# A change to a kernel

A Trainium2 kernel in raw Bass. Each change is traced through the code before it is run; then its result is given, and at the end why.

## The inputs

From the reference program:

~~~python
kernel_name = 'mk_flamingo_gated_d2_seqx_r8_8e7300'
~~~

The reference program's inputs, by name, type and shape:

~~~text
x: float32 [64, 64, 128]
ctx_1024: float32 [64, 64, 128]
g_xattn: float32 [2]
g_ffn: float32 [2]
L0_xattn_Wq: float32 [128, 128]
L0_xattn_bq: float32 [128]
L0_xattn_Wk: float32 [128, 128]
L0_xattn_bk: float32 [128]
L0_xattn_Wv: float32 [128, 128]
L0_xattn_bv: float32 [128]
L0_xattn_Wff: float32 [128, 128]
L0_xattn_bff: float32 [128]
L0_ffn_W_up: float32 [64, 1024]
L0_ffn_A_up: float32 [64, 64, 32]
L0_ffn_B_up: float32 [64, 64, 32]
L0_ffn_scale_up: float32 [1]
L0_ffn_bias_up: float32 [4096]
L0_ffn_W_down: float32 [64, 4096]
L0_ffn_A_down: float32 [64, 32, 64]
L0_ffn_B_down: float32 [64, 32, 64]
L0_ffn_scale_down: float32 [1]
L0_ffn_bias_down: float32 [1024]
L1_xattn_Wq: float32 [128, 128]
L1_xattn_bq: float32 [128]
L1_xattn_Wk: float32 [128, 128]
L1_xattn_bk: float32 [128]
L1_xattn_Wv: float32 [128, 128]
L1_xattn_bv: float32 [128]
L1_ffn_Wg: float32 [4, 128]
L1_ffn_bg: float32 [4]
L1_ffn_Wi: float32 [512, 128]
L1_ffn_Wo: float32 [128, 512]
L1_ffn_A: float32 [4, 4, 128]
L1_ffn_B: float32 [4, 512, 4]
~~~

## The kernel

This version passes the check below. Parts that the changes do not touch are left out, as marked.

~~~python
from contextlib import ExitStack
import concourse.bass as bass
from concourse import mybir
F32 = mybir.dt.float32
BF16 = mybir.dt.bfloat16
U32 = mybir.dt.uint32
I32 = mybir.dt.int32
ALU = mybir.AluOpType
ACT = mybir.ActivationFunctionType
AX_X = mybir.AxisListType.X
ROWS, D = 4096, 128
TILES = ROWS // 128
CHUNK = 4
W = CHUNK * D
CHUNKS = TILES // CHUNK
EXPERTS = 64
EPS = 1e-5
NEWTON = 3
KEEP_UP, KEEP_UP2, KEEP_DOWN, KEEP_DOWN2 = 24, 16, 36, 16
KEEP_TAIL = 12
SCALE = float(D) ** -0.5
HIDDEN, FC = 512, 4
LORA_E, LORA_R = 4, 4
LR = LORA_E * LORA_R
PROJ = LORA_E + LR
def spread(ap, axis, n):
    u = ap.unsqueeze(axis)
    shape = list(u.shape)
    shape[axis] = n
    return u.broadcast_to(shape)
def flamingo_kernel(nc, x_in, ctx_in, consts, gates, rows, cols, attn_w, w_up_router, w_down_router,
                    a_up, b_up, a_down, b_down, bias_up, bias_down, wi_t, wo_t, wg_a, lora_b, out):
    with ExitStack() as ctx:
        def sb(name, n, dt=F32, p=128):
            return ctx.enter_context(nc.sbuf_tensor(name, [p, n], dt))
        def sem(name):
            return ctx.enter_context(nc.semaphore(name))
        banks = ctx.enter_context(nc.psum_tensor("banks", [128, 8, 512], F32))
        x_res = sb("x_res", TILES * D)
# ... lines 40 to 49 left out
        w_att = sb("w_att", 7 * 128)
# ... lines 51 to 61 left out
        newton = sb("newton", 8 * CHUNK)
# ... lines 63 to 86 left out
        def step_buf(region, at, n, k):
            return region[:, at + (k % n) * W:at + (k % n) * W + W]
        def ctx_ring(L, k):
            return step_buf(region_h, 4096, 4, k) if L == 0 else step_buf(region_t, 2048, 4, k)
        A = region_a
# ... lines 92 to 132 left out
        H = region_h
# ... lines 134 to 165 left out
        consts_in, weights_in, small_in = sem("consts_in"), sem("weights_in"), sem("small_in")
        up_raw_in, down_raw_in, router_in = sem("up_raw_in"), sem("down_raw_in"), sem("router_in")
        lora_in, wd_in = sem("lora_in"), sem("wd_in")
        x_in_sem = [sem(f"x_in_{k}") for k in range(CHUNKS)]
# ... lines 170 to 172 left out
        att = [{n: sem(f"att{L}_{n}") for n in names} for L in range(2)]
# ... lines 174 to 193 left out
                  "o_pe y ratio_w ratio_pe ratio h").split()
        ff = {n: sem(f"ff_{n}") for n in fnames}
        stored = sem("stored")
        dve_step, pool_step = sem("dve_step"), sem("pool_step")
        block = ctx.enter_context(nc.Block())
        def here(k):
            return 0 <= k < CHUNKS
        ATT_STEPS = [range(CHUNKS + 5), range(CHUNKS + 3)]
        FF_STEPS = range(CHUNKS + 3)
        UP_CASTS = {2: (0,), 3: (1,), 4: (2,), 8: (3,), 9: (4,), 10: (5,), 11: (6,), 12: (7,)}
        UP_RESTS = {3: (0,), 4: (1,), 9: (2,), 11: (3,)}
        ATT1_EARLY = {3: 0, 6: 1}
        SPLIT = 8
        def split_cast(act, n, raw, hm, lo):
            tb, stage = ((0, 0), (1, 0), (0, 1), (0, 2), (1, 1), (1, 2), (0, 3), (1, 3))[n]
            src = raw[:, tb * 2048:(tb + 1) * 2048]
            if stage == 1:
                act.wait_ge(split_pool, tb + 1)
            if stage == 3:
                act.wait_ge(split_pool, tb + 3)
            dst, part = ((hm[tb], slice(0, 128)), (hm[tb], slice(64, 128)), (lo[tb], slice(0, 64)),
                         (lo[tb], slice(0, 64)))[stage]
            act.activation(dst[part, :], src[part, :], ACT.Copy).then_inc(split_act, 1)
        def split_rest(pool, n, raw, hm, lo):
            tb, part = n % 2, slice(0, 128) if n < 2 else slice(0, 64)
            src = raw[part, tb * 2048:(tb + 1) * 2048]
            pool.wait_ge(split_act, (1, 2, 4, 6)[n])
            pool.tensor_tensor(src, src, (hm if n < 2 else lo)[tb][part, :], ALU.subtract
                               ).then_inc(split_pool, 1)
        def x_blocks(t):
            return (x_bd(t).rearrange("p (n x g i) -> p n x g i", n=4, x=2, g=4),
                    xT[:, t * 128:(t + 1) * 128].rearrange("p (n i) -> p n i", n=4))
        def inverse_std(eng, link, scratch, n, ks, home, done, used):
            w = CHUNK * len(ks)
            m = mv[:, 16 * (n % 2):16 * (n % 2) + 2 * w].rearrange("p (t c) -> p t c", c=2)
            var, half = scratch[:, 0:w], scratch[:, 2 * CHUNK:2 * CHUNK + w]
            y = rstd[:, home:home + w]
            if used:
                eng.wait_ge(*used)
            link(eng.tensor_scalar(var, m[:, :, 1], EPS, None, ALU.add))
            link(eng.tensor_scalar(y.bitcast(I32), var.bitcast(I32), -0.5, float(0x5F3759DF), ALU.mult, ALU.add))
            for i in range(NEWTON):
                link(eng.tensor_tensor(half, y, y, ALU.mult))
                link(eng.tensor_tensor(half, half, var, ALU.mult))
                link(eng.tensor_scalar(half, half, -0.5, 1.5, ALU.mult, ALU.add))
                link(eng.tensor_tensor(y, half, y, ALU.mult))
            link(eng.tensor_tensor(half, m[:, :, 0], y, ALU.mult))
            link(eng.tensor_scalar(shift[:, home:home + w], half, -1.0, None, ALU.mult))
            eng.nop().then_inc(done, 1)
        M_ON_VECTOR = (6, 7)
        def q_out(L, k, eng):
            S = att[L]
            eng.wait_ge(S["q_pe"], k + 1)
            if k >= 2:
                eng.wait_ge(S["s_pe"], k - 1)
            if L == 0:
                eng.tensor_scalar(qT_s(L, k), banks[:, 3, :], bq[L], None, ALU.add).then_inc(S["q"], 1)
            else:
                eng.activation(qT_s(L, k), banks[:, 3, :], ACT.Identity, bias=bq[L]).then_inc(S["q"], 1)
        def linker(eng, step_sem):
            count = [0]
            def link(ins):
                count[0] += 1
                ins.then_inc(step_sem, 1)
                eng.wait_ge(step_sem, count[0])
            return link
        @block.sync
        def _(sp):
            sp.dma_start(x_res[:, 0:W].rearrange("p (t d) -> p t d", t=CHUNK),
                         x_in[0:CHUNK].rearrange("t p d -> p t d")).then_inc(x_in_sem[0], 16)
            sp.dma_start(const[:, :], consts).then_inc(consts_in, 16)
            sp.dma_start(ctx_ring(0, 0).rearrange("p (t d) -> p t d", t=CHUNK),
                         ctx_in[0:CHUNK].rearrange("t p d -> p t d")).then_inc(ctx_in_sem[0], 16)
            sp.dma_start(w_att[:, :], attn_w).then_inc(weights_in, 16)
            sp.dma_start(gate[:, :], gates.broadcast_to([128, 6])).then_inc(small_in, 16)
            sp.dma_start(row_c[:, :], rows.broadcast_to([128, 260])).then_inc(small_in, 16)
            sp.dma_start(col_c[:, :], cols).then_inc(small_in, 16)
            for k in range(1, CHUNKS):
                for i in range(k, k + 1) if k < 4 else range(4, CHUNKS) if k == 4 else ():
                    sp.dma_start(x_res[:, i * W:(i + 1) * W].rearrange("p (t d) -> p t d", t=CHUNK),
                                 x_in[i * CHUNK:(i + 1) * CHUNK].rearrange("t p d -> p t d")
                                 ).then_inc(x_in_sem[i], 16)
                if k >= 4:
                    sp.wait_ge(att[0]["u_pe"], k - 3)
                sp.dma_start(ctx_ring(0, k).rearrange("p (t d) -> p t d", t=CHUNK),
                             ctx_in[k * CHUNK:(k + 1) * CHUNK].rearrange("t p d -> p t d")
                             ).then_inc(ctx_in_sem[k % 4], 16)
                if k == 2:
                    for tb, table in enumerate((b_up, a_up)):
                        for half in range(2):
                            sp.dma_start(raw_up[64 * half:64 * half + 64, tb * 2048:tb * 2048 + 2048],
                                         table).then_inc(up_raw_in, 16)
                if k == 3:
                    sp.dma_start(wu, w_up_router).then_inc(router_in, 16)
                    for half in range(2):
                        sp.dma_start(bup[64 * half:64 * half + 64, :], bias_up).then_inc(router_in, 16)
                    sp.dma_start(bias_rows[:, :], bias_down).then_inc(router_in, 16)
            sp.wait_ge(g_pe, 32)
            for tb, table in enumerate((a_down, b_down)):
                for half in range(2):
                    sp.dma_start(raw_dn[64 * half:64 * half + 64, tb * 2048:tb * 2048 + 2048],
                                 table).then_inc(down_raw_in, 16)
            sp.wait_ge(s2_pe, TILES // 2)
            for half in range(2):
                sp.dma_start(wd_bd[64 * half:64 * half + 64, :].rearrange("p (j x e) -> p j x e", j=64, x=2)[:, :, half, :],
                             w_down_router).then_inc(wd_in, 16)
            sp.wait_ge(split_act, SPLIT + 6)
            for k in range(CHUNKS):
                if k >= 4:
                    sp.wait_ge(att[1]["u_pe"], k - 3)
                sp.dma_start(ctx_ring(1, k).rearrange("p (t d) -> p t d", t=CHUNK),
                             ctx_in[k * CHUNK:(k + 1) * CHUNK].rearrange("t p d -> p t d")
                             ).then_inc(ctx_in_sem[k % 4], 16)
                if k == 3:
                    sp.wait_ge(d1_pe, TILES)
                    sp.dma_start(wi_s, wi_t).then_inc(lora_in, 16)
                    sp.dma_start(wo_s, wo_t).then_inc(lora_in, 16)
                    sp.dma_start(wga_s, wg_a).then_inc(lora_in, 16)
                    for i in range(6):
                        sp.dma_start(lb_raw[i * LR:(i + 1) * LR, :], lora_b).then_inc(lora_in, 16)
            for k in range(CHUNKS):
                sp.wait_ge(ff["y"], k + 1)
                sp.dma_start(out[k * CHUNK:(k + 1) * CHUNK].rearrange("t p d -> p t d"),
                             x_res[:, k * W:(k + 1) * W].rearrange("p (t d) -> p t d", t=CHUNK)
                             ).then_inc(stored, 16)
            sp.wait_ge(stored, 16 * CHUNKS)
        @block.gpsimd
        def _(pool):
            link = linker(pool, pool_step)
            chains = [0]
            def rstd_chain(ks, home, done, used):
                chains[0] += 1
                pool.wait_ge(mv_ready, chains[0])
                inverse_std(pool, link, newton[:, 0:4 * CHUNK], chains[0] - 1, ks, home, done, used)
            def pair_chain(p, S, before):
                used = (S["ln"], 2 * p - 2) if p >= 2 else (before["ln"], 2 * p + 6) if before else None
                rstd_chain((2 * p, 2 * p + 1), 2 * CHUNK * (p % 2), S["stats"], used)
            def lora_factors(n):
                pick = lambda c: sel[:, c:c + 1].broadcast_to([96, HIDDEN])
                if n == 0:
                    pool.wait_ge(lora_in, 16 * 9)
                    link(pool.tensor_copy(lb_hi, lb_raw))
                elif n == 1:
                    link(pool.tensor_tensor(lb_raw, lb_raw, lb_hi, ALU.subtract))
                elif n == 2:
                    link(pool.tensor_copy(lb_mid, lb_raw))
                elif n == 3:
                    link(pool.tensor_tensor(lb_raw, lb_raw, lb_mid, ALU.subtract))
                    link(pool.tensor_tensor(lb_hi, lb_hi, pick(0), ALU.mult))
                elif n == 4:
                    link(pool.tensor_tensor(lb_mid, lb_mid, pick(1), ALU.mult))
                    link(pool.tensor_tensor(lb_part, lb_raw, pick(2), ALU.mult))
                elif n == 5:
                    link(pool.tensor_tensor(lb_part, lb_part, lb_mid, ALU.add))
                    pool.tensor_tensor(lb_part, lb_part, lb_hi, ALU.add).then_inc(ff["lb"], 1)
                    pool.wait_ge(ff["lb"], 1)
            def attention_step(L, j):
                S, before = att[L], att[0] if L else None
                if L == 0 and j == 0:
                    chains[0] += 1
                    pool.wait_ge(bias_ready, 2)
                if j % 2 == 0 and here(j + 2) and (L, j) != (1, 0):
                    pair_chain(j // 2 + 1, S, before)
                k = j
                if here(k):
                    pool.wait_ge(S["ln"], k + 1)
                    xk = x_res[:, k * W:(k + 1) * W].rearrange("p (t d) -> p t d", t=CHUNK)
                    pool.tensor_tensor(xk, xk, spread(bias_x[:, L * 128:(L + 1) * 128], 1, CHUNK),
                                       ALU.add).then_inc(S["xb"], 1)
                    pool.wait_ge(S["xb"], k + 1)
                k = j - 3
                if k in M_ON_VECTOR and L == 0:
                    chains[0] += 1
                elif here(k) and L == 0:
                    rstd_chain((k,), CHUNK * (4 + k % 2), m_stats, (m_ln, k - 1) if k >= 2 else None)
                elif L == 1 and j in (6, 7):
                    pair_chain(j - 6, ff, att[1])
                if L == 1 and 3 <= j < 9:
                    lora_factors(j - 3)
                for n in UP_RESTS.get(j, ()) if L == 0 else ():
                    split_rest(pool, n, raw_up, up_hm, up_lo)
                    pool.wait_ge(split_pool, n + 1)
            for tb in range(2):
                link(pool.memset(up_lo[tb][64:128, :], 0.0))
            pool.memset(region_r[:, :], 0.0).then_inc(tables_up, 1)
            pool.wait_ge(tables_up, 1)
# ... lines 380 to 407 left out
            for part in range(3):
                pool.wait_ge(xbd_ready if part == 0 else s2_pe, TILES)
                v = dn_part[part].rearrange("p (m x i) -> p m x i", m=64, x=2)
                link(pool.memset(v[0:64, :, 1, :], 0.0))
# ... lines 412 to 415 left out
            def ff_step(j):
                k = j - 2
                if here(k):
                    for fc in range(FC):
                        part = slice(fc * W, (fc + 1) * W)
                        pool.wait_ge(ff["h2"], FC * k + fc + 1)
                        pool.wait_ge(ff["h1"], FC * k + fc + 1)
                        if k >= 2 and fc == 0:
                            pool.wait_ge(ff["o_pe"], k - 1)
                        pool.tensor_tensor(h_s(k)[:, part], h1_s[:, part], h2_s[:, part], ALU.add).then_inc(ff["h"], 1)
                if j % 2 == 0 and here(j + 4):
                    pair_chain(j // 2 + 2, ff, att[1])
            for t in range(TILES):
                if t in (16, 24):
                    pair_chain((t - 16) // 8, att[1], att[0])
                pool.wait_ge(y_rows, t + 1)
                xt = x_res[:, t * 128:(t + 1) * 128]
                pool.tensor_tensor(xt, xt, y_r(t), ALU.add).then_inc(x2, 1)
                if t - 24 in ATT1_EARLY:
                    attention_step(1, ATT1_EARLY[t - 24])
            for j in ATT_STEPS[1]:
                if j >= len(ATT1_EARLY):
                    attention_step(1, j)
                if j == CHUNKS:
                    ff_step(0)
                if j == CHUNKS + 1:
                    ff_step(1)
            for j in FF_STEPS[2:]:
                ff_step(j)
        @block.scalar
        def _(act):
            def copy(dst, src):
                return act.activation(dst, src, ACT.Copy)
            act.wait_ge(small_in, 48)
            act.activation(tgate[:, :], gate[:, 0:4], ACT.Tanh).then_inc(gates_ready, 1)
            def normalise(dst, k, pairs, stats_sem, done_sem):
                act.wait_ge(stats_sem, k // 2 + 1 if pairs else k + 1)
                for i in range(CHUNK):
                    j = CHUNK * (k % 4 if pairs else 4 + k % 2) + i
                    ins = act.activation(dst[:, i * D:(i + 1) * D], x_res[:, k * W + i * D:k * W + (i + 1) * D],
                                         ACT.Identity, bias=shift[:, j:j + 1], scale=rstd[:, j:j + 1])
                ins.then_inc(done_sem, 1)
            def attention_step(L, j):
                S = att[L]
                if j == 0:
                    if L == 1:
                        act.wait_ge(db_pe, 32)
                    normalise(ln_s(L, 0), 0, True, S["stats"], S["ln"])
                k = j - 3
                if here(k):
                    act.wait_ge(S["pt_pe"], k + 1)
                    if k >= 2:
                        act.wait_ge(S["u_pe"], k - 1)
                    copy(pT_s(L, k), banks[:, 5, :]).then_inc(S["pt"], 1)
                k = j
                if here(k):
                    act.wait_ge(S["ctxT_pe"], k + 1)
                    if k >= 2:
                        act.wait_ge(S["k_pe"], k - 1)
                    copy(ctxT_s(L, k), banks[:, 0, :]).then_inc(S["ctxT"], 1)
                k = j - 2
                if here(k):
                    act.wait_ge(S["sm"], k + 1)
                    if k >= 2:
                        act.wait_ge(S["pt_pe"], k - 1)
                        act.wait_ge(S["x"], k - 1)
                    for i in range(CHUNK):
                        j2 = (k % 2) * CHUNK + i
                        ins = act.activation(prob_s(L, k)[:, i * D:(i + 1) * D], sm_s(L, k)[:, i * D:(i + 1) * D],
                                             ACT.Exp, bias=negm[:, j2:j2 + 1], scale=SCALE,
                                             accum_out=rsum[:, j2:j2 + 1])
                    ins.then_inc(S["prob"], 1)
                k = j - 1
                if here(k):
                    act.wait_ge(S["k_pe"], k + 1)
                    if k >= 2:
                        act.wait_ge(S["s_pe"], k - 1)
                    act.activation(kT_s(L, k), banks[:, 2, :], ACT.Identity, bias=bk[L]).then_inc(S["k"], 1)
                    if L == 1:
                        q_out(L, k, act)
                k = j - 5
                if L == 0 and here(k):
                    act.wait_ge(m_lnT_pe, k + 1)
                    copy(lnT_all[:, k * W:(k + 1) * W], banks[:, 0, :]).then_inc(m_lnT, 1)
                k = j + 1
                if here(k):
                    if k >= 2:
                        act.wait_ge(S["lnT_pe"], k - 1)
                    normalise(ln_s(L, k), k, True, S["stats"], S["ln"])
                k = j - 4
                if L == 0 and here(k):
                    if k >= 2:
                        act.wait_ge(m_lnT_pe, k - 1)
                        act.wait_ge(m_xt, k - 1)
                    normalise(mln_s(k), k, False, m_stats, m_ln)
                if L == 1 and j == CHUNKS - 1:
                    normalise(f_ln(0), 0, True, ff["stats"], ff["ln"])
                for n in UP_CASTS.get(j, ()) if L == 0 else ():
                    if n == 0:
                        act.wait_ge(up_raw_in, 64)
                    split_cast(act, n, raw_up, up_hm, up_lo)
            for j in ATT_STEPS[0]:
                attention_step(0, j)
            act.wait_ge(ru["log_pe"], 4)
            copy(logT_up.rearrange("p (q t n) -> p t q n", q=4, n=4),
# ... lines 521 to 526 left out
            def x_blocks_out(t):
                if t >= 3:
                    act.wait_ge(s1_pe, t - 2)
                if t == 2:
                    act.wait_ge(tables_up, 2)
                dst, src = x_blocks(t)
                for g in range(3):
                    for x in range(2):
                        q = (g // 2) * 2 + x
                        ins = copy(dst[32 * g:32 * g + 32, :, x, g, :], src[32 * q:32 * q + 32, :, :])
                ins.then_inc(xbd_ready, 1)
# ... lines 538 to 578 left out
            for k in range(4):
# ... lines 580 to 584 left out
                for v in range(0, 8, 2):
# ... lines 586 to 588 left out
                    copy(dst[:, 4 * v:4 * v + 4, :, :], src).then_inc(db_act, 1)
            def ff_front(j):
                k = j
                if here(k):
                    act.wait_ge(ff["lnT_pe"], k + 1)
                    if k >= 3:
                        act.wait_ge(ff["z2_pe"], FC * (k - 2))
                    copy(f_lnT(k), banks[:, 0, :]).then_inc(ff["lnT"], 1)
                k = j - 1
                if here(k):
                    act.wait_ge(ff["exp_in"], k + 1)
                    act.activation(r_exp, r_sh, ACT.Exp).then_inc(ff["exp"], 1)
                k = j + 1
                if here(k):
                    if k >= 2:
                        act.wait_ge(ff["lnT_pe"], k - 1)
                    normalise(f_ln(k), k, True, ff["stats"], ff["ln"])
            def ff_back(j):
                rest = l_rest.rearrange("p (m c) -> p m c", c=LR)
                parts = l_parts.rearrange("p (m six c) -> p m six c", m=2 * CHUNK, six=6)
                k = j - 1
                if here(k):
                    low = l_low.rearrange("p (m c) -> p m c", c=LR)
                    act.wait_ge(ff["low"], k + 1)
                    if k >= 1:
                        act.wait_ge(ff["lora_pe"], k)
                    copy(parts[:, :, 0, :], low).then_inc(ff["hi"], 1)
                    copy(parts[:, :, 2, :], low)
                    copy(parts[:, :, 4, :], low)
                    act.wait_ge(ff["rest"], 2 * k + 1)
                    copy(parts[:, :, 1, :], rest)
                    copy(parts[:, :, 3, :], rest).then_inc(ff["mid"], 1)
                k = j - 2
                if here(k):
                    for fc in range(FC):
                        act.wait_ge(ff["z1_pe"], FC * k + fc + 1)
                        if k >= 1 and fc == 0:
                            act.wait_ge(ff["h"], FC * k)
                        act.activation(h1_s[:, fc * W:(fc + 1) * W], banks[:, 4 + (FC * k + fc) % 3, :],
                                       ACT.Relu).then_inc(ff["h1"], 1)
                k = j - 1
                if here(k):
                    act.wait_ge(ff["rest"], 2 * k + 2)
                    copy(parts[:, :, 5, :], rest).then_inc(ff["parts"], 1)
                    act.wait_ge(ff["ratio_pe"], k + 1)
                    if k >= 1:
                        act.wait_ge(ff["h2"], FC * k)
                    copy(ratio_T, banks[:, 3, :]).then_inc(ff["ratio"], 1)
                    act.wait_ge(ff["lora_pe"], k + 1)
                    if k >= 2:
                        act.wait_ge(ff["z2_pe"], FC * (k - 1))
                    copy(lora_T(k), banks[0:96, 2, :].bitcast(BF16)).then_inc(ff["lora"], 1)
            for j in ATT_STEPS[1]:
                attention_step(1, j)
                if j == CHUNKS:
                    ff_front(0)
                    ff_back(0)
                if j == CHUNKS + 1:
                    ff_front(1)
            ff_back(1)
            for j in FF_STEPS[2:]:
                ff_front(j)
                ff_back(j)
        @block.vector
        def _(dve):
            link = linker(dve, dve_step)
            handed = [0]
            stats_of = []
            def half_statistics(k, place):
                for i in range(CHUNK):
                    at = 6 * (CHUNK * place + i)
                    ins = dve.bn_stats(stat[:, at:at + 6], x_res[:, k * W + i * D:k * W + (i + 1) * D])
                link(ins)
            def statistics(ks, done, count, half_done=False):
                n = handed[0]
                handed[0] += 1
                stats_of.append((done, count))
                if not half_done:
                    for place, k in enumerate(ks):
                        half_statistics(k, place)
                if n >= 2:
                    dve.wait_ge(*stats_of[n - 2])
                for i in range(CHUNK * len(ks)):
                    at = 16 * (n % 2) + 2 * i
                    ins = dve.bn_aggr(mv[:, at:at + 2], stat[:, 6 * i:6 * i + 6])
                ins.then_inc(mv_ready, 1)
                dve.wait_ge(mv_ready, n + 1)
            def stats(L, p):
                for k in (2 * p, 2 * p + 1):
                    if L == 0:
                        dve.wait_ge(x_in_sem[k], 16)
                    else:
                        dve.wait_ge(x2, CHUNK * (k + 1))
                statistics((2 * p, 2 * p + 1), att[L]["stats"], p + 1)
            def attention_step(L, j):
                S = att[L]
                if L == 0 and j == 0:
                    stats(0, 0)
                    inverse_std(dve, link, newton[:, 4 * CHUNK:8 * CHUNK], 0, (0, 1), 0, S["stats"], None)
                k = j - 5
                if L == 0 and here(k):
                    dve.wait_ge(m_ln, k + 1)
                    for i in range(CHUNK):
                        t = k * CHUNK + i
                        ins = dve.transpose(
                            xT[:, t * 128:(t + 1) * 128].rearrange("p (n b r) -> p b n r", n=4, b=4),
                            mln_s(k)[:, i * 128:(i + 1) * 128])
                    ins.then_inc(m_xt, 1)
# ... lines 697 to 712 left out
                if here(k):
                    dve.wait_ge(S["lnT_pe"], k + 1)
                    if k >= 2:
                        dve.wait_ge(S["q_pe"], k - 1)
                    dve.tensor_copy(lnT_s(L, k), banks[:, 1, :]).then_inc(S["lnT"], 1)
                k = j - 3
                if here(k):
                    dve.wait_ge(S["u_pe"], k + 1)
                    if k >= 2:
                        dve.wait_ge(S["o_pe"], k - 1)
                    dve.tensor_copy(uT_s(L, k), banks[:, 6, :]).then_inc(S["u"], 1)
                k = j - 1
                if here(k) and L == 0:
                    q_out(L, k, dve)
                if j % 2 == 0 and here(j + 2) and (L, j) != (1, 0):
                    stats(L, j // 2 + 1)
                if L == 0 and j == 0:
                    dve.wait_ge(gates_ready, 1)
                    dve.wait_ge(vff_pe, 1)
                    link(dve.tensor_tensor(bias_x[:, 0:128], banks[:, 7, 128:256], row_c[:, 0:128], ALU.add))
                    dve.tensor_scalar(w_vff[:, :], banks[:, 7, 0:128], tgate[:, 0:1], None, ALU.mult)
                    dve.tensor_scalar(wout[1], wout[1], tgate[:, 1:2], None, ALU.mult).then_inc(vff_ready, 1)
                    dve.tensor_scalar(bias_x[:, 0:128], bias_x[:, 0:128], tgate[:, 0:1], None,
                                      ALU.mult).then_inc(bias_ready, 1)
# ... lines 737 to 739 left out
                if here(k):
# ... lines 741 to 748 left out
                        ins = dve.scalar_tensor_tensor(xt, banks[:, 7, i * D:(i + 1) * D], rinv[:, i:i + 1],
                                                       xt, ALU.mult, ALU.add)
                    ins.then_inc(S["x"], 1)
                    if L == 0:
                        dve.wait_ge(S["x"], k + 1)
                        statistics((k,), m_stats, k + 1)
                        if k in M_ON_VECTOR:
                            inverse_std(dve, link, newton[:, 4 * CHUNK:8 * CHUNK], handed[0] - 1, (k,),
                                        CHUNK * (4 + k % 2), m_stats, (m_ln, 6))
                    elif j in (6, 7):
                        dve.wait_ge(S["x"], 2 * (j - 6) + 2)
                        statistics((2 * (j - 6), 2 * (j - 6) + 1), ff["stats"], j - 5)
            dve.wait_ge(small_in, 48)
            dve.tensor_copy(vff_tmp[:, 0:128], spread(bv0[:, 0], 1, 128)).then_inc(bv_ready, 1)
            dve.wait_ge(consts_in, 16)
            dve.tensor_copy(ident_b[:, :], ident).then_inc(ident_b_ready, 1)
            for j in ATT_STEPS[0]:
                attention_step(0, j)
            def route(S, lg, log_bank, oh, copies):
                dve.wait_ge(S["lgT_pe"], 1)
                link(dve.tensor_copy(lg, banks[:, log_bank, 0:256]))
# ... lines 770 to 890 left out
            def ff_front(j):
                k = j - 1
                if here(k):
                    dve.wait_ge(ff["proj_pe"], k + 1)
                    pk = proj(k).rearrange("p (t c) -> p t c", c=PROJ)
                    pp = banks[:, 1, 0:CHUNK * PROJ].rearrange("p (t c) -> p t c", c=PROJ)
                    dve.tensor_tensor(pk[:, :, 0:LORA_E], pp[:, :, 0:LORA_E],
                                      spread(row_c[:, 256:260], 1, CHUNK), ALU.add)
                    dve.tensor_copy(pk[:, :, LORA_E:PROJ], pp[:, :, LORA_E:PROJ]).then_inc(ff["proj"], 1)
                    dve.wait_ge(ff["proj"], k + 1)
                    lg = pk[:, :, 0:LORA_E]
                    low = pk[:, :, LORA_E:PROJ].rearrange("p t (e r) -> p t e r", e=LORA_E)
                    e3 = lambda ap: ap.rearrange("p (t e) -> p t e", e=LORA_E)
                    pair = lambda ap: ap.rearrange("p (t e f) -> p t e f", e=LORA_E, f=LORA_E)
                    link(dve.tensor_reduce(r_max, lg, AX_X, ALU.max))
                    dve.tensor_tensor(e3(r_sh), lg, spread(r_max, 2, LORA_E), ALU.subtract).then_inc(ff["exp_in"], 1)
                    other, own = spread(lg, 2, LORA_E), spread(lg, 3, LORA_E)
                    dve.tensor_tensor(pair(r_gt), other, own, ALU.is_gt)
                    link(dve.tensor_tensor(pair(r_eq), other, own, ALU.is_equal))
                    link(dve.tensor_tensor(pair(r_eq), pair(r_eq),
                                           spread(tri.rearrange("p (e f) -> p e f", f=LORA_E), 1, CHUNK), ALU.mult))
                    link(dve.tensor_tensor(r_gt, r_gt, r_eq, ALU.add))
                    link(dve.tensor_reduce(e3(r_rank), pair(r_gt), AX_X, ALU.add))
                    mask = r_mask.rearrange("p (t s e) -> p t s e", s=2, e=LORA_E)
                    link(dve.tensor_tensor(mask, spread(e3(r_rank), 2, 2),
                                           spread(spread(slot_id, 1, CHUNK), 3, LORA_E), ALU.is_equal))
                    if k >= 1:
                        dve.wait_ge(ff["parts"], k)
                    lo4 = l_low.rearrange("p (v t e r) -> p v t e r", v=2, t=CHUNK, e=LORA_E)
                    for s in range(2):
                        ins = dve.tensor_tensor(lo4[:, s], low, spread(mask[:, :, s, :], 3, LORA_R), ALU.mult)
                    link(ins)
                    dve.tensor_tensor(l_low[:, 64:128], l_low[:, 64:128], l_low[:, 0:64],
                                      ALU.subtract).then_inc(ff["low"], 1)
                    dve.wait_ge(ff["exp"], k + 1)
                    link(dve.tensor_tensor(e3(r_pick), mask[:, :, 1, :], e3(r_exp), ALU.mult))
                    if k >= 1:
                        dve.wait_ge(ff["ratio_pe"], k)
                    dve.tensor_reduce(r_ratio, e3(r_pick), AX_X, ALU.add).then_inc(ff["ratio_w"], 1)
                    link(dve.tensor_reduce(r_sum, e3(r_exp), AX_X, ALU.add))
                    link(dve.reciprocal(r_inv, r_sum))
                    link(dve.tensor_scalar(r_w0(k), r_inv, tgate[:, 3:4], None, ALU.mult))
            def ff_back(j):
                k = j - 1
                if here(k):
                    dve.wait_ge(ff["hi"], k + 1)
                    dve.tensor_tensor(m16(l_rest), m16(l_low), parts(0), ALU.subtract).then_inc(ff["rest"], 1)
                k = j - 3
                if here(k):
                    dve.wait_ge(ff["o_pe"], k + 1)
                    for i in range(CHUNK):
                        xt = x_res[:, k * W + i * D:k * W + (i + 1) * D]
                        ins = dve.scalar_tensor_tensor(xt, banks[:, 7, i * D:(i + 1) * D], r_w0(k)[:, i:i + 1], xt,
                                                       ALU.mult, ALU.add)
                    ins.then_inc(ff["y"], 1)
                k = j - 2
                if here(k):
                    dve.wait_ge(ff["ratio"], k + 1)
                    for fc in range(FC):
                        dve.wait_ge(ff["z2_pe"], FC * k + fc + 1)
                        if k >= 1 and fc == 0:
                            dve.wait_ge(ff["h"], FC * k)
                        dve.scalar_tensor_tensor(h2_s[:, fc * W:(fc + 1) * W], banks[:, 4 + (FC * k + fc) % 3, :],
                                                 0.0, ratio_T, ALU.max, ALU.mult).then_inc(ff["h2"], 1)
                        if here(k + 1) and fc == 0:
                            dve.wait_ge(ff["mid"], k + 2)
                            dve.tensor_tensor(m16(l_rest), m16(l_rest), parts(1), ALU.subtract
                                              ).then_inc(ff["rest"], 1)
                elif k == -1:
                    dve.wait_ge(ff["mid"], 1)
                    dve.tensor_tensor(m16(l_rest), m16(l_rest), parts(1), ALU.subtract).then_inc(ff["rest"], 1)
                if j % 2 == 0 and here(j + 4):
                    dve.wait_ge(att[1]["x"], j + 6)
                    statistics((j + 4, j + 5), ff["stats"], j // 2 + 3)
            for j in ATT_STEPS[1]:
                if j >= len(ATT1_EARLY):
                    attention_step(1, j)
                if j == CHUNKS:
                    ff_front(0)
                    ff_back(0)
                if j == CHUNKS + 1:
                    ff_front(1)
            ff_back(1)
            for j in FF_STEPS[2:]:
                ff_front(j)
                ff_back(j)
        @block.tensor
        def _(pe):
            def tiles4(fn):
                for i in range(CHUNK):
                    ins = fn(slice(i * D, (i + 1) * D))
                return ins
            def keep_clock(n, bank=7):
                for i in range(n):
                    pe.matmul(banks[:, bank, 0:128], ident_b[:, :], ident_b[:, :], start=True, stop=True)
            def transpose4(bank, src):
                return tiles4(lambda c: pe.transpose(banks[:, bank, c], src[:, c], ident))
            def router_up(k0, k1):
                if k0 == 0:
                    pe.wait_ge(router_in, 16 * 4)
                    pe.wait_ge(att[0]["k"], CHUNKS)
                pe.wait_ge(m_lnT, k1)
                tok = lnT_all.rearrange("p (n r) -> p n r", r=8)
                n = slice(k0 * 64, k1 * 64)
                for r in range(8):
                    ins = pe.matmul(banks[0:64, 2, n], wu[:, r * 64:(r + 1) * 64], tok[:, n, r],
                                    start=(r == 0), stop=(r == 7))
                ins.then_inc(ru["log_pe"], 1)
            def attention_step(L, j):
                S = att[L]
# ... lines 1001 to 1015 left out
                if here(k):
# ... lines 1017 to 1019 left out
                    if k >= 1:
                        pe.wait_ge(S["ctxT"], k)
                    if L == 0 and here(k - 6):
                        pe.wait_ge(m_lnT, k - 5)
                    transpose4(0, ctx_ring(L, k)).then_inc(S["ctxT_pe"], 1)
                    pe.wait_ge(S["ln"], k + 1)
                    if k >= 1:
                        pe.wait_ge(S["lnT"], k)
                    transpose4(1, ln_s(L, k)).then_inc(S["lnT_pe"], 1)
                if L == 0 and j == 0:
                    pe.wait_ge(weights_in, 16)
                    pe.wait_ge(bv_ready, 1)
                    pe.matmul(banks[:, 7, 0:128], wv0, wff_t, start=True, stop=True)
# ... lines 1033 to 1193 left out
            def gather(k, units):
                for tb, v in units:
                    ohT = (oh_a_T if tb == 0 else oh_b_T).rearrange("p (s m) -> p s m", s=2)[:, :, 64 * k:64 * k + 64]
                    if tb == 1 and v >= 4:
                        pe.wait_ge(db_act if v % 2 == 0 else db_dve, 4 * k + (v - 4) // 2 + 1)
                    elif tb == 1 or v >= 4:
                        n = 8 * k + (v - 4) % 8 + 1
                        pe.wait_ge(da_act, n)
                        pe.wait_ge(da_dve, n)
                    elif k >= 1:
                        pe.wait_ge(db_act if v % 2 == 0 else db_dve, 4 * (k - 1) + (v + 4) // 2 + 1)
                    for oi in range(4):
                        for i in range(3):
                            ins = pe.matmul(banks[:, v % 4, oi * 128:(oi + 1) * 128],
                                            part[i][:, tb, 4 * v + oi, :], ohT, start=(i == 0), stop=(i == 2))
                    ins.then_inc(da_pe if tb == 0 else db_pe, 1)
            early = [(0, v) for v in range(4)]
            later = [(0, v) for v in range(4, 8)] + [(1, v) for v in range(8)]
# ... lines 1212 to 1247 left out
                                                    b_nat[:, at:at + 32],
                                                    u_bd(t)[:, (m * 2 + s) * 64:(m * 2 + s + 1) * 64],
                                                    start=(s == 0), stop=(s == 1))
                        ins.then_inc(d2_pe, 1)
                    if k == 3 and j in ATT1_EARLY:
                        attention_step(1, ATT1_EARLY[j])
            def ff_front(j):
                if j == 0:
                    pe.wait_ge(lora_in, 16 * 9)
                k = j
                if here(k):
                    pe.wait_ge(ff["ln"], k + 1)
                    if k >= 1:
                        pe.wait_ge(ff["lnT"], k)
                    transpose4(0, f_ln(k)).then_inc(ff["lnT_pe"], 1)
                k = j - 3
                if here(k):
                    if k >= 1:
                        pe.wait_ge(ff["y"], k)
                    for i in range(CHUNK):
                        for fc in range(FC):
                            if i == 0:
                                pe.wait_ge(ff["h"], FC * k + fc + 1)
                            ins = pe.matmul(banks[:, 7, i * D:(i + 1) * D],
                                            h_s(k)[:, fc * W + i * D:fc * W + (i + 1) * D],
                                            wo_s[:, fc * 128:(fc + 1) * 128], start=(fc == 0), stop=(fc == FC - 1))
                    ins.then_inc(ff["o_pe"], 1)
                k = j - 2
                if here(k):
                    pe.wait_ge(ff["lora"], k + 1)
                    lv = lora_T(k).rearrange("p (v m) -> p v m", v=2)
                    def slot0(fc, k=k, lv=lv):
                        n = FC * k + fc
                        f = slice(fc * 128, (fc + 1) * 128)
                        if n >= 3:
                            pe.wait_ge(ff["h2"], n - 2)
                        pe.matmul(banks[:, 4 + n % 3, :], wi_s[:, f], f_lnT(k), start=True, stop=False)
                        pe.matmul(banks[:, 4 + n % 3, :], lb_part[:, f], lv[:, 0, :], start=False, stop=True,
                                  ).then_inc(ff["z1_pe"], 1)
                    def slot1(fc, k=k, lv=lv):
                        n = FC * k + fc
                        f = slice(fc * 128, (fc + 1) * 128)
                        pe.wait_ge(ff["h1"], n + 1)
                        pe.matmul(banks[:, 4 + n % 3, :], lb_part[:, f], lv[:, 1, :], start=False, stop=True,
                                  skip_group_check=True).then_inc(ff["z2_pe"], 1)
                    slot0(0)
                    slot0(1)
                    slot1(0)
                    slot0(2)
                    slot1(1)
                    slot0(3)
                    slot1(2)
                k = j
                if here(k):
                    pe.wait_ge(ff["lnT"], k + 1)
                    if k >= 1:
                        pe.wait_ge(ff["proj"], k)
                    for i in range(CHUNK):
                        ins = pe.matmul(banks[:, 1, i * PROJ:(i + 1) * PROJ], f_lnT(k)[:, i * D:(i + 1) * D],
                                        wga_s, start=True, stop=True)
                    ins.then_inc(ff["proj_pe"], 1)
                if here(j - 2):
                    slot1(3)
            def ff_back(j):
                k = j - 1
                if here(k):
                    pe.wait_ge(ff["ratio_w"], k + 1)
                    if k >= 1:
                        pe.wait_ge(ff["ratio"], k)
                    for i in range(CHUNK):
                        ins = pe.matmul(banks[:, 3, i * D:(i + 1) * D],
                                        r_ratio[:, i:i + 1].broadcast_to([128, 128]), ident, start=True, stop=True)
                    ins.then_inc(ff["ratio_pe"], 1)
                    pe.wait_ge(ff["parts"], k + 1)
                    if k >= 1:
                        pe.wait_ge(ff["lora"], k)
                    lp = l_parts.rearrange("p (m c) -> p m c", m=2 * CHUNK)
                    lb = banks[0:96, 2, :].bitcast(BF16).rearrange("p (m c) -> p m c", m=2 * CHUNK)
                    for m in range(2 * CHUNK):
                        ins = pe.transpose(lb[:, m, :], lp[:, m, :], ident_b[:, :])
                    ins.then_inc(ff["lora_pe"], 1)
            for j in ATT_STEPS[1]:
                if j >= len(ATT1_EARLY):
                    attention_step(1, j)
                if j == CHUNKS:
                    ff_front(0)
                    ff_back(0)
                if j == CHUNKS + 1:
                    ff_front(1)
            ff_back(1)
            pe.wait_ge(ff["lb"], 1)
            for n in ("s_ev", "pt", "u", "x"):
                pe.wait_ge(att[1][n], CHUNKS)
            for j in FF_STEPS[2:]:
                ff_front(j)
                ff_back(j)
def kernel(**inputs):
    import numpy as np
    import concourse.bacc as bacc
# ... lines 1347 to 1363 left out
    def t(name):
        return v[name].T
    arrays = {
# ... lines 1367 to 1382 left out
        "bias_down": np.tile(v["L0_ffn_bias_down"].reshape(8, 128), (16, 1)),
# ... lines 1384 to 1390 left out
    for name, a in arrays.items():
        a = np.ascontiguousarray(a)
        feed[f"in_{name}"] = a
        args.append(nc.dram_tensor(f"in_{name}", a.shape, _mybir.dt.from_np(a.dtype), kind="ExternalInput").ap())
    res = nc.dram_tensor("out_x", (TILES, 128, D), _mybir.dt.float32, kind="ExternalOutput").ap()
# ... lines 1396 to 1399 left out
~~~

## The check

Each version is built for the chip and then run in the instruction-level simulator with its race detector on. The run must end, and the outputs must be finite and agree with the reference within bounds. A version can fail by a data race, a semaphore race, a deadlock, NaN or inf, wrong values, a read of memory that it has not written, or a refusal by the build. The simulator fills memory that was never written with NaN and refuses most reads of bytes that still belong to an earlier tile.

## Change 1, to the kernel above

~~~diff
--- before.py
+++ after.py
@@ -200,7 +200,7 @@
             return 0 <= k < CHUNKS
         ATT_STEPS = [range(CHUNKS + 5), range(CHUNKS + 3)]
         FF_STEPS = range(CHUNKS + 3)
-        UP_CASTS = {2: (0,), 3: (1,), 4: (2,), 8: (3,), 9: (4,), 10: (5,), 11: (6,), 12: (7,)}
+        UP_CASTS = {2: (0,), 3: (1,), 6: (2,), 8: (3,), 9: (4,), 10: (5,), 11: (6,), 12: (7,)}
         UP_RESTS = {3: (0,), 4: (1,), 9: (2,), 11: (3,)}
         ATT1_EARLY = {3: 0, 6: 1}
         SPLIT = 8
@@ -259,20 +259,24 @@
             return link
         @block.sync
         def _(sp):
-            sp.dma_start(x_res[:, 0:W].rearrange("p (t d) -> p t d", t=CHUNK),
-                         x_in[0:CHUNK].rearrange("t p d -> p t d")).then_inc(x_in_sem[0], 16)
+            def rows_in(k):
+                sp.dma_start(x_res[:, k * W:(k + 1) * W].rearrange("p (t d) -> p t d", t=CHUNK),
+                             x_in[k * CHUNK:(k + 1) * CHUNK].rearrange("t p d -> p t d")).then_inc(x_in_sem[k], 16)
+            rows_in(0)
+            rows_in(1)
             sp.dma_start(const[:, :], consts).then_inc(consts_in, 16)
             sp.dma_start(ctx_ring(0, 0).rearrange("p (t d) -> p t d", t=CHUNK),
                          ctx_in[0:CHUNK].rearrange("t p d -> p t d")).then_inc(ctx_in_sem[0], 16)
-            sp.dma_start(w_att[:, :], attn_w).then_inc(weights_in, 16)
             sp.dma_start(gate[:, :], gates.broadcast_to([128, 6])).then_inc(small_in, 16)
             sp.dma_start(row_c[:, :], rows.broadcast_to([128, 260])).then_inc(small_in, 16)
             sp.dma_start(col_c[:, :], cols).then_inc(small_in, 16)
+            sp.dma_start(w_att[:, :], attn_w).then_inc(weights_in, 16)
+            rows_in(2)
+            rows_in(3)
             for k in range(1, CHUNKS):
-                for i in range(k, k + 1) if k < 4 else range(4, CHUNKS) if k == 4 else ():
-                    sp.dma_start(x_res[:, i * W:(i + 1) * W].rearrange("p (t d) -> p t d", t=CHUNK),
-                                 x_in[i * CHUNK:(i + 1) * CHUNK].rearrange("t p d -> p t d")
-                                 ).then_inc(x_in_sem[i], 16)
+                if k == 3:
+                    for i in range(4, CHUNKS):
+                        rows_in(i)
                 if k >= 4:
                     sp.wait_ge(att[0]["u_pe"], k - 3)
                 sp.dma_start(ctx_ring(0, k).rearrange("p (t d) -> p t d", t=CHUNK),
@@ -351,9 +355,10 @@
                 S, before = att[L], att[0] if L else None
                 if L == 0 and j == 0:
                     chains[0] += 1
+                if j in (2, 4) or (L, j) == (0, 0):
+                    pair_chain(j // 2 + 1, S, before)
+                if L == 0 and j == 0:
                     pool.wait_ge(bias_ready, 2)
-                if j % 2 == 0 and here(j + 2) and (L, j) != (1, 0):
-                    pair_chain(j // 2 + 1, S, before)
                 k = j
                 if here(k):
                     pool.wait_ge(S["ln"], k + 1)
@@ -366,8 +371,8 @@
                     chains[0] += 1
                 elif here(k) and L == 0:
                     rstd_chain((k,), CHUNK * (4 + k % 2), m_stats, (m_ln, k - 1) if k >= 2 else None)
-                elif L == 1 and j in (6, 7):
-                    pair_chain(j - 6, ff, att[1])
+                elif L == 1 and j in (5, 6):
+                    pair_chain(j - 5, ff, att[1])
                 if L == 1 and 3 <= j < 9:
                     lora_factors(j - 3)
                 for n in UP_RESTS.get(j, ()) if L == 0 else ():
@@ -423,8 +428,8 @@
                         if k >= 2 and fc == 0:
                             pool.wait_ge(ff["o_pe"], k - 1)
                         pool.tensor_tensor(h_s(k)[:, part], h1_s[:, part], h2_s[:, part], ALU.add).then_inc(ff["h"], 1)
-                if j % 2 == 0 and here(j + 4):
-                    pair_chain(j // 2 + 2, ff, att[1])
+                if j in (1, 2):
+                    pair_chain(j + 1, ff, att[1])
             for t in range(TILES):
                 if t in (16, 24):
                     pair_chain((t - 16) // 8, att[1], att[0])
@@ -436,7 +441,7 @@
             for j in ATT_STEPS[1]:
                 if j >= len(ATT1_EARLY):
                     attention_step(1, j)
-                if j == CHUNKS:
+                if j == CHUNKS - 1:
                     ff_step(0)
                 if j == CHUNKS + 1:
                     ff_step(1)
@@ -508,7 +513,7 @@
                         act.wait_ge(m_lnT_pe, k - 1)
                         act.wait_ge(m_xt, k - 1)
                     normalise(mln_s(k), k, False, m_stats, m_ln)
-                if L == 1 and j == CHUNKS - 1:
+                if L == 1 and j == CHUNKS - 2:
                     normalise(f_ln(0), 0, True, ff["stats"], ff["ln"])
                 for n in UP_CASTS.get(j, ()) if L == 0 else ():
                     if n == 0:
@@ -640,12 +645,13 @@
                     copy(lora_T(k), banks[0:96, 2, :].bitcast(BF16)).then_inc(ff["lora"], 1)
             for j in ATT_STEPS[1]:
                 attention_step(1, j)
-                if j == CHUNKS:
+                if j == CHUNKS - 1:
                     ff_front(0)
                     ff_back(0)
+                if j == CHUNKS:
+                    ff_front(1)
                 if j == CHUNKS + 1:
-                    ff_front(1)
-            ff_back(1)
+                    ff_back(1)
             for j in FF_STEPS[2:]:
                 ff_front(j)
                 ff_back(j)
@@ -682,9 +688,6 @@
                 statistics((2 * p, 2 * p + 1), att[L]["stats"], p + 1)
             def attention_step(L, j):
                 S = att[L]
-                if L == 0 and j == 0:
-                    stats(0, 0)
-                    inverse_std(dve, link, newton[:, 4 * CHUNK:8 * CHUNK], 0, (0, 1), 0, S["stats"], None)
                 k = j - 5
                 if L == 0 and here(k):
                     dve.wait_ge(m_ln, k + 1)
@@ -724,7 +727,7 @@
                 k = j - 1
                 if here(k) and L == 0:
                     q_out(L, k, dve)
-                if j % 2 == 0 and here(j + 2) and (L, j) != (1, 0):
+                if j in (2, 4):
                     stats(L, j // 2 + 1)
                 if L == 0 and j == 0:
                     dve.wait_ge(gates_ready, 1)
@@ -755,9 +758,12 @@
                         if k in M_ON_VECTOR:
                             inverse_std(dve, link, newton[:, 4 * CHUNK:8 * CHUNK], handed[0] - 1, (k,),
                                         CHUNK * (4 + k % 2), m_stats, (m_ln, 6))
-                    elif j in (6, 7):
-                        dve.wait_ge(S["x"], 2 * (j - 6) + 2)
-                        statistics((2 * (j - 6), 2 * (j - 6) + 1), ff["stats"], j - 5)
+                    elif j in (5, 6):
+                        dve.wait_ge(S["x"], 2 * (j - 5) + 2)
+                        statistics((2 * (j - 5), 2 * (j - 5) + 1), ff["stats"], j - 4)
+            stats(0, 0)
+            inverse_std(dve, link, newton[:, 4 * CHUNK:8 * CHUNK], 0, (0, 1), 0, att[0]["stats"], None)
+            stats(0, 1)
             dve.wait_ge(small_in, 48)
             dve.tensor_copy(vff_tmp[:, 0:128], spread(bv0[:, 0], 1, 128)).then_inc(bv_ready, 1)
             dve.wait_ge(consts_in, 16)
@@ -959,18 +965,19 @@
                 elif k == -1:
                     dve.wait_ge(ff["mid"], 1)
                     dve.tensor_tensor(m16(l_rest), m16(l_rest), parts(1), ALU.subtract).then_inc(ff["rest"], 1)
-                if j % 2 == 0 and here(j + 4):
-                    dve.wait_ge(att[1]["x"], j + 6)
-                    statistics((j + 4, j + 5), ff["stats"], j // 2 + 3)
+                if j in (1, 2):
+                    dve.wait_ge(att[1]["x"], 2 * j + 4)
+                    statistics((2 * j + 2, 2 * j + 3), ff["stats"], j + 2)
             for j in ATT_STEPS[1]:
                 if j >= len(ATT1_EARLY):
                     attention_step(1, j)
-                if j == CHUNKS:
+                if j == CHUNKS - 1:
                     ff_front(0)
                     ff_back(0)
+                if j == CHUNKS:
+                    ff_front(1)
                 if j == CHUNKS + 1:
-                    ff_front(1)
-            ff_back(1)
+                    ff_back(1)
             for j in FF_STEPS[2:]:
                 ff_front(j)
                 ff_back(j)
@@ -1329,12 +1336,13 @@
             for j in ATT_STEPS[1]:
                 if j >= len(ATT1_EARLY):
                     attention_step(1, j)
-                if j == CHUNKS:
+                if j == CHUNKS - 1:
                     ff_front(0)
                     ff_back(0)
+                if j == CHUNKS:
+                    ff_front(1)
                 if j == CHUNKS + 1:
-                    ff_front(1)
-            ff_back(1)
+                    ff_back(1)
             pe.wait_ge(ff["lb"], 1)
             for n in ("s_ev", "pt", "u", "x"):
                 pe.wait_ge(att[1][n], CHUNKS)
~~~

### Trace

1. The hunks, in order.
 - `UP_CASTS`: cast n=2 moves from ACT step 4 to step 6 (`split_act`, `split_pool`, `up_hm[0]` partitions 64-127).
 - sync: `rows_in(k)` replaces the inline loads. Chunks 1, 2, 3 and 4-7 are issued earlier, and `w_att` after the small loads.
 - Pool: `pair_chain(1)` for L=0 goes ahead of the `bias_ready` wait. The FF chains move to steps 5 and 6 and to ff_step 1 and 2. ff_step(0) runs after step 7.
 - ACT: `f_ln(0)` is normalised at step 6, not 7.
 - ACT, DVE, PE: ff_front(0) follows step 7, ff_front(1) step 8, ff_back(1) step 9.
 - DVE: `stats(0,0)`, the first `inverse_std` and `stats(0,1)` precede the `small_in` wait. FF statistics move to steps 5, 6 and ff_back 1, 2.

2. Casts. ACT step 2 gives `split_act`=1 and step 3 gives 2. Pool step 3 waits 1 and step 4 waits 2, giving `split_pool`=2. Cast n=2 is stage 1 with tb=0 and waits `split_pool`>=1, already met by step 6. Pool step 9 waits `split_act`>=4, reached by n=3 at step 8, and step 11 waits 6, reached by n=5 at step 10. The list order is unchanged, so the waits keep their meaning.

3. Loads. Chunks 0 to 7 are each loaded once: 0, 1, 2, 3 up front and 4-7 at k==3. Each has its own `x_in_sem`, waited on with 16 in `stats`. `small_in` still collects 48 from three DMAs, and every printed reader waits for all 48. The Trainium skill's DMA page makes only the full count mean landed data; each such wait here asks for it. `w_att` keeps `weights_in`.

4. DVE start. n=0 is stats(0,0), which gives `mv_ready`=1. `inverse_std` runs on columns 16*(0%2) and increments att0 `stats`. n=1 is stats(0,1), `mv_ready`=2, in `mv` columns 16-31. Pool sets chains=1, then `pair_chain(1)` makes it 2 and waits `mv_ready`>=2. That follows the DVE's nop, so the `stats` increments are ordered 1 then 2. EPS and the other operands are immediates; no constant load is needed. `newton` is split into 0:16 for Pool and 16:32 for DVE. Home is 8..15 for p=1, disjoint from 0..7.

5. Is `bias_ready` still waited on before its reader? Pool's `xk` add comes later in step 0, after the moved wait. DVE reaches that bias without needing chain 1. No cycle.

6. Chain order against statistics order, L=0. DVE: pair 1, then j=2 pair 2, j=4 pair 3 ahead of that step's single-chunk statistics. Pool: pair 1, j=2 pair 2, j=3 m0, j=4 pair 3 then m1. The old guard gave j=0, 2, 4 for L=0 and 2, 4 for L=1; the new text gives the same. The index k of the DVE's x block is partly left out; it is untouched.

7. L=1 order. DVE: j=4 pair 3, j=5 FF pair 0, j=6 FF pair 1, ff_back(1) pair 2, ff_back(2) pair 3. Pool: j=4 pair 3, j=5 `pair_chain(0)`, j=6 `pair_chain(1)`, ff_step(1) `pair_chain(2)`, ff_step(2) `pair_chain(3)`. They match one to one. Counts handed over: j-4 = 1, 2, then j+2 = 3, 4.

8. Can the x waits be met? With x of chunk j-3 at step j (the step range `CHUNKS + 3` fits that), j=5 has x=3 against 2, and j=6 has x=4 against 4. ff_back(1), after step 9, has 7 against 2*1+4=6; ff_back(2) has 8 against 8.

9. `rstd` homes. FF p=0 waits att1 `ln`>=6, given at ACT step 4. p=1 waits 8, given at ACT step 6 by `ln_s(1,7)`, which precedes `f_ln(0)`. `f_ln(0)` needs FF stats 1, from Pool step 5. p=2 waits ff `ln`>=2: `f_ln(1)` is in ff_front(0). p=3 waits 4: `f_ln(3)` is in ff_front(2). Consumers: `f_ln(2)` needs stats 2, `f_ln(4)` in ff_front(3) needs 3, `f_ln(6)` in ff_front(5) needs 4. All are met without a cycle.

10. Bank 0. ff_front(0) on PE issues `transpose4(0, f_ln(0))` after only `lora_in`>=144 and `ff["ln"]`>=1. Formerly ACT raised that at step 7, after copying bank 0 for chunk 7; now it is raised at step 6, before that copy. So `ff["ln"]` no longer guards the bank. What else does? The K projection of chunk 7 must wait att1 `ctxT`>=8. If it is issued in PE step 7, PE is held there. Likewise the proj matmuls on bank 1 need the DVE's `lnT` copy of chunk 7, which the Q projection must await. Those lines of attention_step are left out. The printed shape suggests projection in step k: ACT evacuates `banks[:, 2, :]` for k=j-1, just as DVE evacuates `proj` for k=j-1 after PE projects k=j. That would close both banks, but it is not shown.

11. `f_ln(0)` is written one step earlier. Its previous holder, if it shares the ring of `ln_s(1, ·)`, would be chunk 6, whose transpose no `lnT_pe` wait of ACT has reached at step 6. The region definitions are left out, so this stays open.

12. Interleave at the FF front. PE ff_front(1): transpose waits ff `lnT`>=1 and `ln`>=2, both from ACT ff_front(0). Proj of k=1 waits `lnT`>=2 and `proj`>=1. DVE ff_front(1) gives `proj`=1 from `proj_pe`=1, then waits `exp`>=1. ACT gives it after copying lnT(1), whose transpose precedes PE's proj wait. Progress.

13. ff_back(1) after step 9. ACT waits `low`>=1 (DVE ff_front(1)), gives `hi`; DVE gives `rest`=1; ACT gives `mid`; DVE gives `rest`=2; ACT gives `parts`; PE has `ratio_w`=1, issues bank 3 and bank 2; ACT copies them. None needs step 10. Pool ff_step(1) needs only `mv_ready`.

14. Banks 2 and 3 in ff_back(1). ACT's step 8 evacuated K and Q of chunk 7 and comes before its `exp` and `parts`. `ratio_w` follows `exp` on DVE, so bank 3 is ordered; `parts` orders bank 2. Banks 4-6 are first used by FF after the `s_ev`, `pt`, `u`, `x` waits with 8.

15. `lora_in`>=144 at PE step 7: sync issues those nine DMAs after `d1_pe` at k==3, with no dependence on PE step 7. Its later context loads wait only on `u_pe`. No cycle.

16. Weighing. Semaphore counts, chain order, homes and progress all close. The riskiest new access is the PE write to bank 0 in ff_front(0), with bank 1 beside it. It would be closed by the projection waits `ctxT`>=8 and `lnT`>=8 within PE step 7, which the printed stage offsets suggest but do not show. The early `f_ln(0)` write is the second residue. No printed line shows a fault; the forecast is a pass, with a data race as the alternative.

Verdict before the run: it passes the check (chance of passing: 70 in 100).

### Result

The version failed with a data race.

~~~text
PsumBankConflict: PSUM bank conflict (core 0): PE WRITE(banks) and the earlier Activation READ(banks) both use PSUM bank 0, partitions 0-31, and nothing orders them: the earlier instruction is Activation instruction #518 and engine PE is only synchronized with Activation instructions through #517.
Prior Instruction I-2043 : ACT Activation wait:S[att1_k_pe]>=6 out=[dt.float32@region_x_set+512:[[4096, 128], [1, 512]]] in=[dt.float32@banks_set:[[4096, 128], [1, 512]], 0, 1, 0] func=ActivationFunctionType.Copy  update:S[att1_ctxT]++1
Current Instruction I-8967 :  PE Matmult wait:S[ff_ln]>=1 out=[dt.float32@banks_set:[[4096, 128], [1, 128]]] in=[dt.float32@const_set:[[472, 128], [1, 128]], dt.float32@region_h_set:[[16384, 128], [1, 128]]] start_tensor_calc=True stop_tensor_calc=True is_transpose=True tile_size=(128, 128) tile_position=(0, 0) 
~~~

## Trying a fix

Step 10 found it. Activation #518 is `copy(ctxT_s(L, k), banks[:, 0, :])` of chunk 7 (`att1_k_pe`>=6); the PE write is `transpose4(0, f_ln(0))`, past `ff_ln`>=1 but synchronized only through #517. PE needs `ctxT`>=8 there, and `lnT`>=8 for step 10's bank 1.

~~~diff
--- before.py
+++ after.py
@@ -1262,4 +1262,6 @@
                 if j == 0:
                     pe.wait_ge(lora_in, 16 * 9)
+                    for n in ("ctxT", "lnT"):
+                        pe.wait_ge(att[1][n], CHUNKS)
                 k = j
                 if here(k):
~~~

The eighth `ctxT` and `lnT` increments come from the last attention copies of banks 0 and 1, so both FF writes follow them. Those copies need chunk 7's transposes and the projections of chunk 5, likely all issued before `ff_front(0)`, so no cycle is expected. The remaining risk is the earlier write of `f_lnT(0)` or the router scratch over storage that attention still reads, whose layout is left out. A pass is favoured. Chance of passing: 74 in 100.

The patched version passed the check.

The pass confirms the `ctxT` wait as a cure and shows that neither wait deadlocks; the patched version was not run on a chip. The `lnT` line was not tested alone, so a race on bank 1 is not proven, and what else orders it rests on left-out lines. If that wait is needed at all, it is for the `proj` matmuls, which write bank 1; placed before `transpose4`, it also holds back writes to bank 0, which do not need it.

## Why change 1 failed

The deciding rule is in the Trainium skill's PSUM page: two engines on one bank and quadrant must be ordered, reads included. A semaphore increment on a compute instruction orders the raising engine's compute up to that instruction, and the work that this engine had itself waited for by then, but not what the engine issues later.

Before the change, ACT ran `normalise(f_ln(0), ...)` at the end of step 7, after that step's context copy, so `ff["ln"]`>=1 ordered the copy without naming it. `ff_front(0)` has no other printed wait ahead of that transpose that does so: `if k >= 1` skips the `ff["lnT"]` wait before it.

The results on a chip could be wrong: overlap raises a collision error and mostly spoils the read, and an earlier transpose would overwrite chunk 7's context outright.

The trace in hindsight. Step 10 found the exact pair and wrote that `ff["ln"]` "no longer guards the bank". It then took a K projection of chunk 7 within PE step 7 from a resemblance to `proj`, and step 16 let that assumption carry the pass. The run refutes it: no `ctxT`>=8 wait came first.

What was printed favoured a race. The change removed the only visible order, and ACT takes K of chunk 7 from bank 2 only in step 8, which fits a projection in PE step 8 as well. Pulling `ff_front(0)` ahead of step 8 could therefore lose that order too.

The bank 1 concern in step 10 stays open: no run tested it alone, and DVE issues the `lnT` copy ahead of that step's `uT` copy, so a PE wait on `u` in left-out lines may already order it. Step 13 is wrong that Pool's `ff_step(1)` needs only `mv_ready`: its `pair_chain(2, ff, att[1])` also waits for `ff["ln"]`>=2, as step 9 has it, and ACT's `ff_front(0)` meets that wait, so this slip did not decide the result. The early `f_ln(0)` write left open in step 11 stands unchanged in the patched version, which the simulator accepted.

To carry over. When a producer's semaphore is raised a pipeline step earlier or its consumer moves ahead of another step, list every earlier access, read or write, to the PSUM banks and buffers that the old positions ordered. Count a replacement wait only if it is seen, not inferred from a neighbouring stage's pattern.
